# Prefetching the next block's input and first key tiles on the sync queue of the Perceiver layer kernel

A Trainium2 kernel in raw Bass, reviewed for correctness before it was run.

## The reference

~~~python
import numpy as np
import jax
import jax.numpy as jnp
def _softmax(x, axis=-1):
    return jax.nn.softmax(x, axis=axis)
def _gelu(x):
    return jax.nn.gelu(x, approximate=True)
def _silu(x):
    return jax.nn.silu(x)
def _sigmoid(x):
    return jax.nn.sigmoid(x)
def _layernorm(x, axis=-1, eps=1e-05):
    m = jnp.mean(x, axis=axis, keepdims=True)
    v = jnp.var(x, axis=axis, keepdims=True)
    return (x - m) / jnp.sqrt(v + eps)
def _scatter_add(tgt, idx, src, axis=0):
    return tgt.at[idx].add(src)
def _segment_sum(src, seg, n):
    return jax.ops.segment_sum(src, seg, n)
kernel_name = 'mk_perceiver_d1_seqx_r4_56fbec'
def setup_inputs(seed: int=0):
    np.random.seed(seed)
    _w = jnp.asarray
    def _rec_inputs():
        import jax
        import jax.numpy as jnp
        _rk = jax.random.key(seed)
        x = 7.22e-05 + 1 * jax.random.normal(jax.random.fold_in(_rk, 1), (128, 32, 256), jnp.float32)
        _lenS = 32 - jax.random.randint(jax.random.fold_in(_rk, 7), (128,), 0, max(1, 32 // 4) + 1, jnp.int32)
        _lenS2 = 257 - jax.random.randint(jax.random.fold_in(_rk, 8), (128,), 0, max(1, 257 // 4) + 1, jnp.int32)
        _ctx_1024P = jax.random.normal(jax.random.fold_in(_rk, 11), (128, 16, 256), jnp.float32)
        _ctx_1024c = jax.random.dirichlet(jax.random.fold_in(_rk, 511), 0.3 * jnp.ones((16,), jnp.float32), (128, 257))
        _ctx_1024t = jnp.einsum('bsk,bkd->bsd', _ctx_1024c, _ctx_1024P)
        _ctx_1024t = _ctx_1024t * jax.lax.rsqrt(jnp.mean(jnp.square(_ctx_1024t)) + 1e-12) * 0.953939
        ctx_1024 = 4.13588e-05 + 0.999923 * (_ctx_1024t + 0.3 * jax.random.normal(jax.random.fold_in(_rk, 611), (128, 257, 256), jnp.float32))
        return (x, ctx_1024)
    x, ctx_1024 = _rec_inputs()
    def _L0_xattn_setup():
        import jax, jax.numpy as jnp
        import numpy as np
        C = 256
        B, SQ, SKV = (4, 512, 512)
        key = jax.random.key(seed)
        ks = jax.random.split(key, 10)
        s = 1.0 / np.sqrt(C)
        return {'x': jax.random.normal(ks[0], (B, SQ, C), jnp.float32), 'content_embeddings': jax.random.normal(ks[1], (B, SKV, C), jnp.float32), 'Wq': jax.random.normal(ks[2], (C, C), jnp.float32) * s, 'bq': jnp.zeros((C,), jnp.float32), 'Wk': jax.random.normal(ks[3], (C, C), jnp.float32) * s, 'bk': jnp.zeros((C,), jnp.float32), 'Wv': jax.random.normal(ks[4], (C, C), jnp.float32) * s, 'bv': jnp.zeros((C,), jnp.float32), 'Wo': jax.random.normal(ks[5], (C, C), jnp.float32) * s, 'bo': jnp.zeros((C,), jnp.float32)}
    _L0_xattn_all = _L0_xattn_setup()
    _L0_xattn_in = {k: v for k, v in _L0_xattn_all.items() if k in ('Wq', 'bq', 'Wk', 'bk', 'Wv', 'bv', 'Wo', 'bo')}
    del _L0_xattn_all
    def _L0_attn_setup():
        import jax, jax.numpy as jnp
        import numpy as np
        B, L, D, DI, N, R = (2, 512, 256, 512, 16, 64)
        def _forward(x, in_w, in_b, conv_w, conv_b, x_proj_w, x_proj_b, dt_w, dt_b, A_log, D_param, out_w, out_b):
            b, l, d = x.shape
            di = in_w.shape[0]
            h = x @ in_w.T + in_b
            hc = jnp.transpose(h, (0, 2, 1))
            hc = jax.lax.conv_general_dilated(hc, conv_w, window_strides=(1,), padding=[(1, 1)], dimension_numbers=('NCH', 'OIH', 'NCH'), feature_group_count=di)
            hc = hc + conv_b[None, :, None]
            u = jax.nn.silu(jnp.transpose(hc, (0, 2, 1)))
            A = -jnp.exp(A_log)
            x_dbl = u @ x_proj_w.T + x_proj_b
            r = dt_w.shape[1]
            delta_lr, Bm = (x_dbl[..., :r], x_dbl[..., r:])
            delta = jax.nn.softplus(delta_lr @ dt_w.T + dt_b)
            deltaA = jnp.exp(jnp.einsum('bld,dn->bldn', delta, A))
            deltaBu = jnp.einsum('bld,bln->bldn', delta * u, Bm)
            def step(carry, inp):
                dA, dBu = inp
                carry = dA * carry + dBu
                return (carry, carry.sum(-1))
            init = jnp.zeros((b, di, A.shape[1]), dtype=deltaA.dtype)
            _, ys = jax.lax.scan(step, init, (jnp.swapaxes(deltaA, 0, 1), jnp.swapaxes(deltaBu, 0, 1)))
            y = jnp.swapaxes(ys, 0, 1) + u * D_param
            return y @ out_w.T + out_b
        key = jax.random.key(seed)
        ks = jax.random.split(key, 10)
        g = lambda k, shape, s: jax.random.normal(k, shape, dtype=jnp.float32) * s
        return {'x': g(ks[0], (B, L, D), 1.0), 'in_w': g(ks[1], (DI, D), 0.02), 'in_b': jnp.zeros((DI,), jnp.float32), 'conv_w': g(ks[2], (DI, 1, 3), 0.2), 'conv_b': jnp.zeros((DI,), jnp.float32), 'x_proj_w': g(ks[3], (R + N, DI), 0.02), 'x_proj_b': jnp.zeros((R + N,), jnp.float32), 'dt_w': g(ks[4], (DI, R), 0.02), 'dt_b': jnp.zeros((DI,), jnp.float32), 'A_log': g(ks[5], (DI, N), 1.0), 'D_param': g(ks[6], (DI,), 1.0), 'out_w': g(ks[7], (D, DI), 0.02), 'out_b': jnp.zeros((D,), jnp.float32)}
    _L0_attn_all = _L0_attn_setup()
    _L0_attn_in = {k: v for k, v in _L0_attn_all.items() if k in ('in_w', 'in_b', 'conv_w', 'conv_b', 'x_proj_w', 'x_proj_b', 'dt_w', 'dt_b', 'A_log', 'D_param', 'out_w', 'out_b')}
    del _L0_attn_all
    def _L0_ffn_setup():
        import jax, jax.numpy as jnp
        import numpy as np
        HIDDEN = 256
        INNER = 1024
        def _weight_quant(w):
            scale = 1.0 / jnp.clip(jnp.mean(jnp.abs(w)), 1e-05)
            wq = jnp.clip(jnp.round(w * scale), -1.0, 1.0) / scale
            return w + jax.lax.stop_gradient(wq - w)
        def _act_quant(x):
            scale = 127.0 / jnp.clip(jnp.max(jnp.abs(x), axis=-1, keepdims=True), 1e-05)
            xq = jnp.clip(jnp.round(x * scale), -128.0, 127.0) / scale
            return x + jax.lax.stop_gradient(xq - x)
        def _bitlinear(x, w):
            return jnp.einsum('bsi,oi->bso', _act_quant(x), _weight_quant(w))
        key = jax.random.key(seed)
        k0, k1, k2, k3 = jax.random.split(key, 4)
        x = jax.random.normal(k0, (4, 512, HIDDEN), dtype=jnp.float32)
        w_gate = jax.random.normal(k1, (INNER, HIDDEN), dtype=jnp.float32) / np.sqrt(HIDDEN)
        w_up = jax.random.normal(k2, (INNER, HIDDEN), dtype=jnp.float32) / np.sqrt(HIDDEN)
        w_down = jax.random.normal(k3, (HIDDEN, INNER), dtype=jnp.float32) / np.sqrt(INNER)
        return {'x': x, 'w_gate': w_gate, 'w_up': w_up, 'w_down': w_down}
    _L0_ffn_all = _L0_ffn_setup()
    _L0_ffn_in = {k: v for k, v in _L0_ffn_all.items() if k in ('w_gate', 'w_up', 'w_down')}
    del _L0_ffn_all
    return {'x': x, 'ctx_1024': ctx_1024, 'L0_xattn_Wq': _L0_xattn_in['Wq'], 'L0_xattn_bq': _L0_xattn_in['bq'], 'L0_xattn_Wk': _L0_xattn_in['Wk'], 'L0_xattn_bk': _L0_xattn_in['bk'], 'L0_xattn_Wv': _L0_xattn_in['Wv'], 'L0_xattn_bv': _L0_xattn_in['bv'], 'L0_xattn_Wo': _L0_xattn_in['Wo'], 'L0_xattn_bo': _L0_xattn_in['bo'], 'L0_attn_in_w': _L0_attn_in['in_w'], 'L0_attn_in_b': _L0_attn_in['in_b'], 'L0_attn_conv_w': _L0_attn_in['conv_w'], 'L0_attn_conv_b': _L0_attn_in['conv_b'], 'L0_attn_x_proj_w': _L0_attn_in['x_proj_w'], 'L0_attn_x_proj_b': _L0_attn_in['x_proj_b'], 'L0_attn_dt_w': _L0_attn_in['dt_w'], 'L0_attn_dt_b': _L0_attn_in['dt_b'], 'L0_attn_A_log': _L0_attn_in['A_log'], 'L0_attn_D_param': _L0_attn_in['D_param'], 'L0_attn_out_w': _L0_attn_in['out_w'], 'L0_attn_out_b': _L0_attn_in['out_b'], 'L0_ffn_w_gate': _L0_ffn_in['w_gate'], 'L0_ffn_w_up': _L0_ffn_in['w_up'], 'L0_ffn_w_down': _L0_ffn_in['w_down']}
def reference(x, ctx_1024, L0_xattn_Wq, L0_xattn_bq, L0_xattn_Wk, L0_xattn_bk, L0_xattn_Wv, L0_xattn_bv, L0_xattn_Wo, L0_xattn_bo, L0_attn_in_w, L0_attn_in_b, L0_attn_conv_w, L0_attn_conv_b, L0_attn_x_proj_w, L0_attn_x_proj_b, L0_attn_dt_w, L0_attn_dt_b, L0_attn_A_log, L0_attn_D_param, L0_attn_out_w, L0_attn_out_b, L0_ffn_w_gate, L0_ffn_w_up, L0_ffn_w_down):
    import jax
    import jax.numpy as jnp
    def _L0_xattn_ref(x, content_embeddings, Wq, bq, Wk, bk, Wv, bv, Wo, bo):
        import jax, jax.numpy as jnp
        import numpy as np
        C = 256
        B, SQ, SKV = (4, 512, 512)
        queries = x @ Wq.T + bq
        keys = content_embeddings @ Wk.T + bk
        values = content_embeddings @ Wv.T + bv
        scale = 1.0 / jnp.sqrt(jnp.asarray(C, x.dtype))
        scores = jnp.einsum('bqc,bkc->bqk', queries, keys) * scale
        attn = jax.nn.softmax(scores, axis=-1)
        attended = jnp.einsum('bqk,bkc->bqc', attn, values)
        out = x + attended
        return out @ Wo.T + bo
    def _L0_attn_ref(x, in_w, in_b, conv_w, conv_b, x_proj_w, x_proj_b, dt_w, dt_b, A_log, D_param, out_w, out_b):
        import jax, jax.numpy as jnp
        import numpy as np
        B, L, D, DI, N, R = (2, 512, 256, 512, 16, 64)
        def _forward(x, in_w, in_b, conv_w, conv_b, x_proj_w, x_proj_b, dt_w, dt_b, A_log, D_param, out_w, out_b):
            b, l, d = x.shape
            di = in_w.shape[0]
            h = x @ in_w.T + in_b
            hc = jnp.transpose(h, (0, 2, 1))
            hc = jax.lax.conv_general_dilated(hc, conv_w, window_strides=(1,), padding=[(1, 1)], dimension_numbers=('NCH', 'OIH', 'NCH'), feature_group_count=di)
            hc = hc + conv_b[None, :, None]
            u = jax.nn.silu(jnp.transpose(hc, (0, 2, 1)))
            A = -jnp.exp(A_log)
            x_dbl = u @ x_proj_w.T + x_proj_b
            r = dt_w.shape[1]
            delta_lr, Bm = (x_dbl[..., :r], x_dbl[..., r:])
            delta = jax.nn.softplus(delta_lr @ dt_w.T + dt_b)
            deltaA = jnp.exp(jnp.einsum('bld,dn->bldn', delta, A))
            deltaBu = jnp.einsum('bld,bln->bldn', delta * u, Bm)
            def step(carry, inp):
                dA, dBu = inp
                carry = dA * carry + dBu
                return (carry, carry.sum(-1))
            init = jnp.zeros((b, di, A.shape[1]), dtype=deltaA.dtype)
            _, ys = jax.lax.scan(step, init, (jnp.swapaxes(deltaA, 0, 1), jnp.swapaxes(deltaBu, 0, 1)))
            y = jnp.swapaxes(ys, 0, 1) + u * D_param
            return y @ out_w.T + out_b
        return _forward(x, in_w, in_b, conv_w, conv_b, x_proj_w, x_proj_b, dt_w, dt_b, A_log, D_param, out_w, out_b)
    def _L0_ffn_ref(x, w_gate, w_up, w_down):
        import jax, jax.numpy as jnp
        import numpy as np
        HIDDEN = 256
        INNER = 1024
        def _weight_quant(w):
            scale = 1.0 / jnp.clip(jnp.mean(jnp.abs(w)), 1e-05)
            wq = jnp.clip(jnp.round(w * scale), -1.0, 1.0) / scale
            return w + jax.lax.stop_gradient(wq - w)
        def _act_quant(x):
            scale = 127.0 / jnp.clip(jnp.max(jnp.abs(x), axis=-1, keepdims=True), 1e-05)
            xq = jnp.clip(jnp.round(x * scale), -128.0, 127.0) / scale
            return x + jax.lax.stop_gradient(xq - x)
        def _bitlinear(x, w):
            return jnp.einsum('bsi,oi->bso', _act_quant(x), _weight_quant(w))
        gate = jax.nn.silu(_bitlinear(x, w_gate))
        up = _bitlinear(x, w_up)
        return _bitlinear(gate * up, w_down)
    x = x + _L0_xattn_ref(_layernorm(x, axis=-1), ctx_1024, L0_xattn_Wq, L0_xattn_bq, L0_xattn_Wk, L0_xattn_bk, L0_xattn_Wv, L0_xattn_bv, L0_xattn_Wo, L0_xattn_bo)
    x = x + _L0_attn_ref(_layernorm(x, axis=-1), L0_attn_in_w, L0_attn_in_b, L0_attn_conv_w, L0_attn_conv_b, L0_attn_x_proj_w, L0_attn_x_proj_b, L0_attn_dt_w, L0_attn_dt_b, L0_attn_A_log, L0_attn_D_param, L0_attn_out_w, L0_attn_out_b)
    x = x + _L0_ffn_ref(_layernorm(x, axis=-1), L0_ffn_w_gate, L0_ffn_w_up, L0_ffn_w_down)
    return x
_drawn_inputs = setup_inputs
def setup_inputs(seed=0):
    import zlib
    import numpy as np
    out = dict(_drawn_inputs(seed))
    spreads = {'L0_xattn_bq': (0.0, 0.554),
     'L0_xattn_bk': (0.0, 0.8),
     'L0_xattn_bv': (0.0, 0.1),
     'L0_xattn_bo': (0.0, 0.1),
     'L0_attn_in_b': (0.0, 0.766),
     'L0_attn_conv_b': (0.0, 0.304),
     'L0_attn_x_proj_b': (0.0, 0.313),
     'L0_attn_dt_b': (0.0, 0.8),
     'L0_attn_out_b': (0.0, 0.1)}
    factors = {'L0_attn_x_proj_w': 8.0, 'L0_attn_dt_w': 8.0, 'L0_attn_A_log': 5.03}
    for name, (base, spread) in spreads.items():
        noise = np.random.default_rng([zlib.crc32(name.encode()), seed]).standard_normal(out[name].shape)
        drawn = base * np.exp(spread * noise) if base else spread * noise
        out[name] = jnp.asarray(drawn.astype(out[name].dtype))
    for name, factor in factors.items():
        out[name] = (out[name] * factor).astype(out[name].dtype)
    return out
~~~

## The kernel before

This version passed the check below.

Parts that the change does not touch are left out, as marked.

~~~python
import concourse.bass as bass
from concourse import mybir
from contextlib import ExitStack
SEQS, LEN, DIM, KEYS = 128, 32, 256, 257
INNER, STATES, RANK, HIDDEN = 512, 16, 64, 1024
P = 128
BLOCKS = 8
TOK = SEQS * LEN // BLOCKS
BSEQ = SEQS // BLOCKS
GROUPS = TOK // P
GSEQ = P // LEN
HALVES = DIM // P
TILES = INNER // P
KT = HIDDEN // P
CPT = 11
SLOTS = TILES * CPT
BG = 4
EPS = 1e-5
MAGIC = 12582912.0
SCALE = DIM ** -0.5
DROWS = RANK + 1
XROWS = DROWS + STATES
A, B, D, E = range(4)
KEY_LOADS = (("t", 0), ("t", 1), ("n", 0), ("t", 2), ("n", 1), ("t", 3), ("n", 2), ("n", 3))
RING = 8
PREP_P = 9
KB_AT = 260
Y_AT = 0
LEAD = {"scalar": 1, "gpsimd": 3, "vector": 0, "tensor": -1}
POST = [
# ... lines 31 to 51 left out
PRE = [
# ... lines 53 to 91 left out
LAST = [
# ... lines 93 to 113 left out
PREPARE = [
# ... lines 115 to 132 left out
SCAN = _scan_slots()
def state_buffer(odd, g):
    return (g + SLOTS % RING * odd) % RING
PAIRED = (2, 4, 6)
PAIR_LAG = 4
SUMS = [[k for k in range(CPT) if k + 2 * (k in PAIRED) == c] for c in range(CPT)]
SUM_SLOTS = [c for c in range(CPT) if SUMS[c]]
# ... lines 140 to 154 left out
AGENDA = _agenda(("prepare", PREPARE), ("post", POST), ("pre", PRE))
LAST_AGENDA = _agenda(("post", LAST))
def perceiver_layer(nc, t, out):
    f32, bf16 = mybir.dt.float32, mybir.dt.bfloat16
    ALU, ACT, AX = mybir.AluOpType, mybir.ActivationFunctionType, mybir.AxisListType
    ctx = ExitStack()
    with ctx:
        def sb(name, shape, dt=f32):
            return ctx.enter_context(nc.sbuf_tensor(name, shape, dt))
        per_block = {}
        def sem(name, per):
            s = ctx.enter_context(nc.semaphore(name))
# ... lines 167 to 175 left out
        ident = sb("ident", [P, P])
        own_seq = sb("own_seq", [P, GSEQ])
        qk_w = sb("qk_w", [P, HALVES, DIM])
        vo_w = sb("vo_w", [P, HALVES, DIM])
# ... lines 180 to 201 left out
        pw = sb("pw", [P, GROUPS])
        x_in = [sb(f"x_in{i}", [P, GROUPS, DIM]) for i in range(2)]
        res = sb("res", [P, GROUPS, DIM])
        u = [sb(f"u{i}", [P, TILES, TOK]) for i in range(2)]
# ... lines 206 to 208 left out
        state = [sb(f"state{i}", [P, 2, TOK]) for i in range(RING)]
        keys = [sb(f"keys{i}", [P, GSEQ * HALVES * KEYS]) for i in range(3)]
        keys_t = [keys[KEY_LOADS.index(("t", i)) % 3][:, :].rearrange("p (s h k) -> p s h k", s=GSEQ, h=HALVES)
                  for i in range(GROUPS)]
        keys_n = [keys[KEY_LOADS.index(("n", i)) % 3][:, 0:GSEQ * 2 * DIM]
                  .rearrange("p (s k d) -> p s k d", s=GSEQ, k=2) for i in range(GROUPS)]
        keys_l = [sb(f"keys_l{i}", [P, DIM]) for i in range(2)]
        xn_t = sb("xn_t", [P, HALVES, TOK])
        soft = sb("soft", [P, TILES, TOK])
# ... lines 218 to 220 left out
        probs = [sb(f"probs{i}", [P, KEYS]) for i in range(2)]
        p_last = sb("p_last", [P, GSEQ])
        p_t = sb("p_t", [P, 2, P])
        pl_t = sb("pl_t", [P, P])
# ... lines 225 to 252 left out
        acc = ctx.enter_context(nc.psum_tensor("acc", [P, TOK], f32))
        decay = ctx.enter_context(nc.psum_tensor("decay", [P, 3, BSEQ, LEN], f32))
        bank = ctx.enter_context(nc.psum_tensor("bank", [P, 4, TOK], f32))
# ... lines 256 to 283 left out
        zeroed = sem("zeroed", 0)
        x_loaded = sem("x_loaded", 16)
        keys_t_loaded = [sem(f"keys_t_loaded{i}", 32) for i in range(2)]
        keys_n_loaded = [sem(f"keys_n_loaded{i}", 64) for i in range(2)]
        b_stored = sem("b_stored", 16)
        b_loaded = [sem(f"b_loaded{i}", 16) for i in range(BG)]
        x1_stored = sem("x1_stored", 16)
        res_loaded = sem("res_loaded", 16)
        out_stored = sem("out_stored", 16)
# ... lines 293 to 297 left out
        rstd_ready = [sem(f"rstd_ready{k}", 1) for k in range(3)]
        xn_ready = [sem(f"xn_ready{k}", GROUPS) for k in range(3)]
        turned_done = [sem(f"turned_done{k}", HALVES) for k in range(2)]
        xn_t_ready = [sem(f"xn_t_ready{k}", HALVES) for k in range(2)]
        res_biased = [sem(f"res_biased{k}", 1) for k in range(2)]
        kb_ready = sem("kb_ready", GROUPS)
        q_done = sem("q_done", HALVES)
        q_ready = sem("q_ready", HALVES)
        scores_done = sem("scores_done", GROUPS)
        max_done = sem("max_done", GROUPS)
        nmax_done = sem("nmax_done", GROUPS)
        ebias_ready = sem("ebias_ready", GROUPS)
        probs_ready = sem("probs_ready", GROUPS)
        rsum_ready = sem("rsum_ready", GROUPS)
        p_last_ready = sem("p_last_ready", GROUPS)
        p_turned = sem("p_turned", GROUPS)
        p_t_ready = sem("p_t_ready", GROUPS)
        z_done = sem("z_done", GROUPS)
        z_ready = sem("z_ready", GROUPS)
        z_turned = sem("z_turned", GROUPS)
        z_t_ready = sem("z_t_ready", GROUPS)
        attn_done = sem("attn_done", 2)
        x1_ready = sem("x1_ready", 2)
        h_done = sem("h_done", TILES)
        h_ready = sem("h_ready", TILES)
        conv_done = sem("conv_done", 2 * TILES)
        tanh_done = sem("tanh_done", TILES)
        u_ready = sem("u_ready", TILES)
        xp_done = sem("xp_done", 1)
        x_dbl_ready = sem("x_dbl_ready", 1)
        dt_done = sem("dt_done", TILES)
        delta_ready = sem("delta_ready", TILES)
        w_done = sem("w_done", TILES)
        decay_ready = sem("decay_ready", SLOTS)
        input_ready = sem("input_ready", SLOTS)
        scan_done = sem("scan_done", SLOTS)
        paired = sem("paired", TILES * len(PAIRED))
        summed = sem("summed", TILES * len(SUM_SLOTS))
        y_ready = sem("y_ready", TILES)
        mixed = sem("mixed", 2)
        x2_ready = sem("x2_ready", 2)
        xmax_done = sem("xmax_done", 1)
        xclip_done = sem("xclip_done", 1)
        alphas_ready = sem("alphas_ready", 4)
        beta_ready = sem("beta_ready", GROUPS)
        x_scaled = sem("x_scaled", GROUPS)
        xq_turned = sem("xq_turned", HALVES)
        xq_t_ready = sem("xq_t_ready", HALVES)
        gate_done = sem("gate_done", 2 * GROUPS)
        up_done = sem("up_done", 2 * GROUPS)
        gate_tanh = sem("gate_tanh", 2 * GROUPS)
        gated = sem("gated", 2 * GROUPS)
        hid_ready = sem("hid_ready", 2 * GROUPS)
        hmax_done = sem("hmax_done", GROUPS)
        hclip_done = sem("hclip_done", GROUPS)
        hinv_done = sem("hinv_done", GROUPS)
        hscale_ready = sem("hscale_ready", GROUPS)
        h_scaled = sem("h_scaled", GROUPS)
        hq_turned = sem("hq_turned", 2 * GROUPS)
        hq_t_ready = sem("hq_t_ready", 2 * GROUPS)
        down_done = sem("down_done", GROUPS)
        out_ready = sem("out_ready", GROUPS)
        block = ctx.enter_context(nc.Block())
        def slots(engine, j, par, pre, scan, post):
            for step in range(2 * SLOTS):
                slot, second = divmod(step, 2)
                at = slot + LEAD[engine]
                if second and at < 0 and post:
                    yield "chunk", j - 2, at + SLOTS, par
                if second and 0 <= at < SLOTS and scan:
                    yield "chunk", j - 1, at, 1 - par
                if second and at >= SLOTS and pre:
                    yield "chunk", j, at - SLOTS, par
                for stage, part, g in (AGENDA if pre or scan else LAST_AGENDA)[step]:
                    if stage == "post" and post:
                        yield part, j - 2, g, par
                    if stage == "pre" and pre:
                        yield part, j, g, par
                    if stage == "prepare" and not scan and not post:
                        yield part, 0, g, par
        def ffn_banks(g, scan):
            return (A, B) if scan or g % 2 == 0 else (D, E)
        def phases(phase, eng):
            phase(0, 0, True, False, False)
            phase(1, 1, True, True, False)
            for j in range(2, BLOCKS):
                phase(j, j % 2, True, True, True)
            phase(BLOCKS, 0, False, True, True)
            phase(BLOCKS + 1, 1, False, False, True)
        @block.sync
        def _(sp):
            sp.dma_start(wq_s, t["Wq"]).then_inc(q_loaded, 16)
            sp.dma_start(wk_s, t["Wk"]).then_inc(q_loaded, 16)
            sp.dma_start(bias_s[:, 0, :], t["bq"]).then_inc(q_loaded, 16)
            sp.dma_start(bias_s[:, 1, :], t["bk"]).then_inc(q_loaded, 16)
            def load_mixer_weights():
                sp.dma_start(ob_row[:, :], t["out_b"].partition_broadcast(P)).then_inc(w_loaded, 16)
                sp.dma_start(cols[:, 0:MID, :], t["cols"]).then_inc(w_loaded, 16)
                sp.dma_start(neg_a[:, :, :], t["A_log"]).then_inc(w_loaded, 16)
                sp.dma_start(xp_b[:, :], t["x_proj_b"]).then_inc(w_loaded, 16)
                sp.dma_start(in_w[:, :, :], t["in_wT"]).then_inc(w_loaded, 16)
                sp.dma_start(xp_w[:, :, :], t["x_proj_wT"]).then_inc(w_loaded, 16)
                sp.dma_start(dt_w[:, :], t["dt_wT"]).then_inc(w_loaded, 16)
                sp.dma_start(out_w[:, :, :], t["out_wT"]).then_inc(w_loaded, 16)
            def load_ffn_weights():
                sp.dma_start(ffn_f[0], t["w_gateT"]).then_inc(f_loaded[0], 16)
                sp.dma_start(ffn_f[1], t["w_upT"]).then_inc(f_loaded[1], 16)
                sp.dma_start(ffn_f[2], t["w_downT0"]).then_inc(f_loaded[2], 16)
                sp.dma_start(ffn_f[3], t["w_downT1"]).then_inc(f_loaded[3], 16)
            def phase(j, par, pre, scan, post):
                def load_keys(k):
                    if k < 3:
                        reach(sp, z_done, j, 0)
                    else:
                        kind, g = KEY_LOADS[k - 3]
                        reach(sp, scores_done if kind == "t" else z_done, j, g + 1)
                    kind, g = KEY_LOADS[k]
                    if kind == "t":
                        sp.dma_start(keys_t[g], t["keys_t"][j * GROUPS + g]).then_inc(keys_t_loaded[g % 2], 16)
                    else:
                        sp.dma_start(keys_n[g], t["keys_n"][j * GROUPS + g]).then_inc(keys_n_loaded[g % 2], 16)
                        if j == 0:
                            sp.wait_ge(prep_p, PREP_P)
                        sp.dma_start(keys_l[g % 2][0:GSEQ, :], t["keys_l"][j * GROUPS + g])\
                            .then_inc(keys_n_loaded[g % 2], 16)
                if pre and scan:
                    reach(sp, x1_stored, j - 2, 16)
                    sp.dma_start(x_in[par][:, :, :], t["x"][j]).then_inc(x_loaded, 16)
                if post:
                    reach(sp, out_stored, j - 2, 0)
                    sp.dma_start(res[:, :, :], t["x1_scratch"][j - 2]).then_inc(res_loaded, 16)
                if pre:
                    for k in range(3):
                        load_keys(k)
                    if not scan:
                        load_mixer_weights()
                        load_ffn_weights()
                    for k in range(3, len(KEY_LOADS)):
                        load_keys(k)
                    reach(sp, res_biased[1], j, 1)
                    sp.dma_start(t["x1_scratch"][j], x_in[par][:, :, :]).then_inc(x1_stored, 16)
                    reach(sp, x_dbl_ready, j, 1)
                    reach(sp, b_loaded[BG - 1], j - 1, 16)
                    sp.dma_start(t["b_scratch"], x_dbl[DROWS:XROWS, :]).then_inc(b_stored, 16)
                if post:
                    reach(sp, out_ready, j - 2, GROUPS)
                    sp.dma_start(out[j - 2], res[:, :, :]).then_inc(out_stored, 16)
            phases(phase, sp)
            sp.wait_ge(out_stored, 16 * BLOCKS)
            sp.wait_ge(x1_stored, 16 * BLOCKS)
            sp.wait_ge(b_stored, 16 * BLOCKS)
        @block.gpsimd
        def _(pool):
            nc.gpsimd.memset(ones, 1.0).then_inc(prep_p, 1)
            nc.gpsimd.memset(eps4[:, :], EPS).then_inc(prep_p, 1)
            nc.gpsimd.memset(magic[:, :], MAGIC).then_inc(prep_p, 1)
            nc.gpsimd.memset(unmagic[:, :], -MAGIC).then_inc(prep_p, 1)
            nc.gpsimd.memset(neg1[:, :], -1.0).then_inc(prep_p, 1)
            nc.gpsimd.memset(pw[:, :], -0.5).then_inc(prep_p, 1)
            nc.gpsimd.memset(pl_t[:, :], 0.0).then_inc(prep_p, 1)
            for i in range(2):
                nc.gpsimd.memset(keys_l[i][:, :], 0.0).then_inc(prep_p, 1)
            pool.wait_ge(prep_p, PREP_P)
            def rsqrt(k, block_):
                reach(pool, moments_ready[k], block_, GROUPS)
                nc.gpsimd.tensor_tensor(ve[k][:, :], mv[k][:, :, 1], eps4[:, :], ALU.add).then_inc(var_ready[k], 1)
                nc.gpsimd.tensor_tensor(nm[k][:, :], mv[k][:, :, 0], neg1[:, :], ALU.mult).then_inc(nm_ready[k], 1)
                reach(pool, var_ready[k], block_, 1)
                nc.gpsimd.tensor_tensor(rstd[k][:, :], ve[k][:, :], pw[:, :], ALU.pow).then_inc(rstd_ready[k], 1)
                reach(pool, nm_ready[k], block_, 1)
                reach(pool, rstd_ready[k], block_, 1)
                nc.gpsimd.tensor_tensor(nmr[k][:, :], nm[k][:, :], rstd[k][:, :], ALU.mult).then_inc(nmr_ready[k], 1)
            def add_row(k, block_, x, row):
                nc.gpsimd.tensor_tensor(x[:, :, :], x[:, :, :], row[:, :].unsqueeze(1).to_broadcast((P, GROUPS, DIM)),
                                        ALU.add).then_inc(res_biased[k], 1)
            def quantise(i):
                to = (gate_q[:, :, :].rearrange("p h n -> p (h n)"), up_q[:, :, :].rearrange("p h n -> p (h n)"),
                      down_q[:, 0:KT // 2, :].rearrange("p k n -> p (k n)"),
                      down_q[:, KT // 2:KT, :].rearrange("p k n -> p (k n)"))[i]
                n = min(i, 2)
                pool.wait_ge(scales_ready, 1)
                nc.gpsimd.tensor_scalar(ffn_f[i], ffn_f[i], inv_s[:, n:n + 1], MAGIC, ALU.mult, ALU.add)\
                    .then_inc(quantising, 1)
                pool.wait_ge(quantising, 2 * i + 1)
                nc.gpsimd.tensor_scalar(ffn_f[i], ffn_f[i], -MAGIC, 1.0, ALU.add, ALU.mult).then_inc(quantising, 1)
                pool.wait_ge(quantising, 2 * i + 2)
                nc.gpsimd.tensor_scalar(to, ffn_f[i], 1.0, -1.0, ALU.min, ALU.max).then_inc(quantised, 1)
            def phase(j, par, pre, scan, post):
                for part, b, g, odd in slots("gpsimd", j, par, pre, scan, post):
                    if part == "chunk":
                        m, n, count, _ = SCAN[g]
                        if b == 0 and g == 0:
                            pool.wait_ge(quantised, 4)
                        if g % CPT == 0:
                            reach(pool, w_done, b, m + 1)
                        if m == 0:
                            for k in range(n * BG // STATES, (n + count - 1) * BG // STATES + 1):
                                reach(pool, b_loaded[k], b, 16)
                        user = g - RING
                        reach(pool, summed, *((b, sums_to(user)) if user >= 0 else (b - 1, sums_to(user + SLOTS))))
                        nc.gpsimd.tensor_tensor(
                            state[state_buffer(odd, g)][:, 0:count, :],
                            w[:, m, :].unsqueeze(1).to_broadcast((P, count, TOK)),
                            brep[:, n:n + count, :], ALU.mult).then_inc(input_ready, 1)
                        done = g - PAIR_LAG
                        if done >= 0 and done % CPT in PAIRED:
                            reach(pool, scan_done, b, done + 1)
                            s = state[state_buffer(odd, done)]
                            nc.gpsimd.tensor_tensor(s[:, 0, :], s[:, 0, :], s[:, 1, :], ALU.add).then_inc(paired, 1)
                    elif part == "rstd3":
                        rsqrt(2, b)
                    elif part == "rstd1":
                        rsqrt(0, b)
                    elif part == "rstd2":
                        rsqrt(1, b)
                    elif part == "add1":
                        reach(pool, xn_ready[0], b, GROUPS)
                        if b == 0:
                            pool.wait_ge(w_ready, 2)
                        add_row(0, b, x_in[par], vo_row)
                    elif part == "add2":
                        reach(pool, xn_ready[1], b, GROUPS)
                        add_row(1, b, x_in[par], ob_row)
                    elif part == "quantise":
                        quantise(g)
                    elif part == "mixer_weights":
                        pool.wait_ge(w_loaded, 16 * 8)
                    elif part == "times_u":
                        reach(pool, delta_ready, b, g + 1)
                        reach(pool, input_ready, b - 1, (g + 1) * CPT)
                        nc.gpsimd.tensor_tensor(w[:, g, :], delta[:, g, :], u[par][:, g, :], ALU.mult)\
                            .then_inc(w_done, 1)
            phases(phase, pool)
        @block.scalar
        def _(act):
            act.dma_start(x_in[0][:, :, :], t["x"][0]).then_inc(x_loaded, 16)
            act.dma_start(ident[:, :], t["ident"]).then_inc(a_loaded, 16)
            act.dma_start(own_seq[:, :], t["own_seq"]).then_inc(a_loaded, 16)
            act.dma_start(bias_s[:, 2, :], t["bv"]).then_inc(v_loaded, 16)
            act.dma_start(wv_s, t["Wv"]).then_inc(v_loaded, 16)
            act.dma_start(o_w[:, :, :], t["WoT"]).then_inc(v_loaded, 16)
            act.dma_start(vo_row[:, :], t["bo"].partition_broadcast(P)).then_inc(v_loaded, 16)
            act.wait_ge(prep_p, PREP_P)
            def phase(j, par, pre, scan, post):
                def normed(k, block_, x, to):
                    reach(act, nmr_ready[k], block_, 1)
                    for i in range(GROUPS):
                        nc.scalar.activation(to[:, i, :], x[:, i, :], ACT.Identity, bias=nmr[k][:, i:i + 1],
                                             scale=rstd[k][:, i:i + 1]).then_inc(xn_ready[k], 1)
                for part, b, g, odd in slots("scalar", j, par, pre, scan, post):
                    if part == "chunk":
                        m, n, count, to = SCAN[g]
# ... lines 550 to 579 left out
                    elif part == "tanh":
                        reach(act, gate_done, b, g + 1)
                        after(act, hid_ready, b, g - 1)
                        nc.scalar.activation(sg[g % 2][:, :], bank[:, ffn_banks(g // 2, scan)[0], :], ACT.Tanh,
                                             scale=ag[:, g // 2:g // 2 + 1]).then_inc(gate_tanh, 1)
                    elif part == "scale_h":
# ... lines 586 to 588 left out
                    elif part == "h_evac":
                        after(act, down_done, b, g)
                        for k in range(2):
                            reach(act, hq_turned, b, 2 * g + k + 1)
                            nc.scalar.activation(hq_t[:, k * KT // 2:(k + 1) * KT // 2, :].rearrange("p k t -> p (k t)"),
                                                 bank[:, ffn_banks(g, scan)[k], :], ACT.Identity,
                                                 bias=unmagic[:, 0:1]).then_inc(hq_t_ready, 1)
                    elif part == "xn1":
                        normed(0, b, x_in[par], xn)
                    elif part == "xn2":
                        normed(1, b, x_in[par], xn)
                    elif part in ("evac1", "evac2"):
                        k = int(part[-1]) - 1
# ... lines 602 to 623 left out
                    elif part == "p_evac":
                        reach(act, p_turned, b, g + 1)
                        after(act, z_done, b, g)
                        nc.scalar.activation(p_t[:, :, :].rearrange("p k q -> p (k q)"), bank[:, E, 0:2 * P], ACT.Copy)
                        nc.scalar.activation(pl_t[0:GSEQ, :], bank[0:GSEQ, E, 2 * P:3 * P], ACT.Copy)\
                            .then_inc(p_t_ready, 1)
                    elif part == "z_evac":
                        reach(act, z_done, b, g + 1)
                        reach(act, rsum_ready, b, g + 1)
                        after(act, z_turned, b, g)
# ... lines 634 to 660 left out
                    elif part == "b_load":
                        n = STATES // BG
                        if b == 0 and g == 0:
                            act.wait_ge(quantised, 4)
                        reach(act, b_stored, b, 16)
# ... lines 666 to 678 left out
        def _(dve):
# ... lines 680 to 725 left out
            def scales():
# ... lines 727 to 732 left out
                link(nc.vector.tensor_scalar(ffn_s[:, 2:3], ffn_s[:, 2:3], 1.0 / 127.0, None, ALU.mult))
            def phase(j, par, pre, scan, post):
                def stats(k, block_, x):
                    for i in range(GROUPS):
                        nc.vector.bn_stats(raw[k][:, i, :], x[:, i, :]).then_inc(stats_done[k], 1)
                    reach(dve, stats_done[k], block_, GROUPS)
                    nc.vector.memset(wait_v[:, :], 0.0)
                    for i in range(GROUPS):
                        nc.vector.bn_aggr(mv[k][:, i, :], raw[k][:, i, :]).then_inc(moments_ready[k], 1)
                def y(block_, odd, m):
                    reach(dve, summed, block_, (m + 1) * len(SUM_SLOTS))
                    nc.vector.scalar_tensor_tensor(u[odd][:, m, :], u[odd][:, m, :], cols[:, D_SKIP, m:m + 1],
                                                   acc[:, :], ALU.mult, ALU.add).then_inc(y_ready, 1)
                for part, b, g, odd in slots("vector", j, par, pre, scan, post):
                    if part == "chunk":
                        m, n, count, of = SCAN[g]
# ... lines 749 to 751 left out
                        nc.vector.tensor_tensor_scan(flat, decay[:, of:of + count, :, :].rearrange("p c q l -> p (c q l)"),
                                                     flat, 0.0, ALU.mult, ALU.add).then_inc(scan_done, 1)
                        if g % CPT == Y_AT and m:
                            y(b, odd, m - 1)
                    elif part == "qk":
# ... lines 757 to 791 left out
                    elif part == "gate":
                        reach(dve, gate_tanh, b, g + 1)
                        up_a = ffn_banks(g // 2, scan)[0]
                        nc.vector.scalar_tensor_tensor(sg[g % 2][:, :], sg[g % 2][:, :], 1.0, bank[:, up_a, :],
                                                       ALU.add, ALU.mult).then_inc(gated, 1)
                    elif part == "hidden":
                        reach(dve, gated, b, g + 1)
                        reach(dve, up_done, b, g + 1)
                        half = slice(g % 2 * TOK, (g % 2 + 1) * TOK)
                        up_b = ffn_banks(g // 2, scan)[1]
                        after(dve, hq_turned, b, 2 * (g // 2 - 1))
                        nc.vector.tensor_tensor(hid[g // 2 % 2][:, half], sg[g % 2][:, :], bank[:, up_b, :], ALU.mult)\
# ... lines 804 to 818 left out
                    elif part == "finish":
                        reach(dve, down_done, b, g + 1)
                        reach(dve, beta_ready, b, g + 1)
                        nc.vector.scalar_tensor_tensor(res[:, g, :], bank[:, ffn_banks(g, scan)[0], 0:DIM], beta[:, g:g + 1],
                                                       res[:, g, :], ALU.mult, ALU.add).then_inc(out_ready, 1)
                    elif part == "y_last":
                        y(b, par, TILES - 1)
                    elif part == "stats1":
                        reach(dve, x_loaded, b, 16)
                        stats(0, b, x_in[par])
                    elif part == "stats2":
                        reach(dve, x1_ready, b, 2)
                        stats(1, b, x_in[par])
                    elif part == "s_max":
                        reach(dve, scores_done, b, g + 1)
                        one = slice(g, g + 1)
                        nc.vector.tensor_scalar(kb[:, one], bank[:, D, KB_AT:KB_AT + 1], kb_const[:, 0:1], None, ALU.add)\
# ... lines 836 to 848 left out
                    elif part == "x1":
                        reach(dve, attn_done, b, g + 1)
                        if g == 0:
                            reach(dve, res_biased[0], b, 1)
                        r = x_in[par][:, 2 * g:2 * g + 2, :].rearrange("p g d -> p (g d)")
                        nc.vector.tensor_tensor(r, bank[:, (D, E)[g], :], r, ALU.add).then_inc(x1_ready, 1)
                    elif part == "conv":
# ... lines 856 to 869 left out
        def _(pe):
# ... lines 871 to 884 left out
            last.then_inc(prep_mm, 1)
            def phase(j, par, pre, scan, post):
                halves = turned = downs = 0
                def a_free(b):
# ... lines 889 to 891 left out
                def b_free(b):
                    after(pe, hid_ready, b, halves)
                    after(pe, hq_t_ready, b, 2 * turned)
                for part, b, g, odd in slots("tensor", j, par, pre, scan, post):
                    if part == "chunk":
                        m, c = divmod(g, CPT)
                        if c == 0:
                            reach(pe, y_ready, b, m)
                        for k in SUMS[c]:
                            s = m * CPT + k
                            if k in PAIRED:
                                reach(pe, paired, b, pairs_to(s))
                            else:
                                reach(pe, scan_done, b, s + 1)
                            for i in range(1 if k in PAIRED else SCAN[s][2]):
                                last = mm(acc[:, :], ident[:, :], state[state_buffer(odd, s)][:, i, :],
                                          k == 0 and i == 0, k == CPT - 1)
                        if SUMS[c]:
                            last.then_inc(summed, 1)
# ... lines 911 to 944 left out
                    elif part == "up":
                        if g == 0:
                            reach(pe, xq_t_ready, b, HALVES)
                        if b == 0 and g == 0:
                            pe.wait_ge(quantised, 4)
                        tok = slice(g // 2 * P, (g // 2 + 1) * P)
                        part_w = slice(g % 2 * TOK, (g % 2 + 1) * TOK)
                        to_a, to_b = ffn_banks(g // 2, scan)
                        if scan:
                            a_free(b)
                        elif g == 2:
                            reach(pe, delta_ready, b, TILES)
                        elif g % 2:
                            reach(pe, gated, b, g)
                        else:
                            after(pe, out_ready, b, g // 2 - 1)
                        for h in range(HALVES):
                            last = mm(bank[:, to_a, :], xq_t[:, h, tok], gate_q[:, h, part_w], h == 0, h == HALVES - 1)
                        last.then_inc(gate_done, 1)
                        if scan:
                            b_free(b)
                        elif g % 2:
                            reach(pe, hid_ready, b, g)
                        else:
                            after(pe, hq_t_ready, b, 2 * (g // 2 - 1))
                        for h in range(HALVES):
# ... lines 971 to 973 left out
                    elif part == "h_turn":
                        reach(pe, h_scaled, b, g + 1)
                        to = ffn_banks(g, scan)
                        if scan:
                            a_free(b)
                        for k in range(KT):
                            if k == KT // 2 and scan:
                                b_free(b)
                            last = nc.tensor.transpose(bank[:, to[2 * k // KT], k % (KT // 2) * P:(k % (KT // 2) + 1) * P],
# ... lines 983 to 986 left out
                    elif part == "down":
                        reach(pe, hq_t_ready, b, 2 * g + 2)
                        if scan:
                            a_free(b)
                        for k in range(KT):
                            last = mm(bank[:, ffn_banks(g, scan)[0], 0:DIM], hq_t[:, k, :], down_q[:, k, :],
                                      k == 0, k == KT - 1)
                        last.then_inc(down_done, 1)
                        downs += 1
                    elif part in ("turn1", "turn2"):
# ... lines 997 to 1000 left out
                        if k == 0:
                            reach(pe, delta_ready, b - 1, TILES)
                        else:
                            reach(pe, x1_ready, b, 2)
                        for h in range(HALVES):
# ... lines 1006 to 1018 left out
                    elif part == "score":
                        reach(pe, q_ready, b, HALVES)
                        reach(pe, keys_t_loaded[g % 2], b, 16 * (g // 2 + 1))
                        after(pe, probs_ready, b, g)
                        for d in range(HALVES):
                            mm(bank[:, D, KB_AT:KB_AT + 1], xn_t[:, d, g * P:(g + 1) * P], kb_col[:, d:d + 1],
                               d == 0, d == HALVES - 1)
                        for d in range(HALVES):
                            for i in range(GSEQ):
                                at = g * P + i * LEN
                                last = mm(bank[i * LEN:(i + 1) * LEN, D, 0:KEYS], q_t[:, d, at:at + LEN],
                                          keys_t[g][:, i, d, :], d == 0, d == HALVES - 1)
                        last.then_inc(scores_done, 1)
                    elif part == "p_turn":
                        reach(pe, p_last_ready, b, g + 1)
                        after(pe, z_t_ready, b, g)
                        for k in range(2):
                            nc.tensor.transpose(bank[:, E, k * P:(k + 1) * P], probs[g % 2][:, k * P:(k + 1) * P],
                                                ident[:, :])
                        nc.tensor.transpose(bank[0:GSEQ, E, 2 * P:3 * P], p_last[:, :], ident[:, :]).then_inc(p_turned, 1)
                    elif part == "attend":
                        reach(pe, p_t_ready, b, g + 1)
                        reach(pe, keys_n_loaded[g % 2], b, 32 * (g // 2 + 1))
                        mm(bank[:, E, 0:DIM], pl_t[:, :], keys_l[g % 2][:, :], True, False)
                        for k in range(2):
                            for i in range(GSEQ):
                                last = mm(bank[i * LEN:(i + 1) * LEN, E, 0:DIM], p_t[:, k, i * LEN:(i + 1) * LEN],
                                          keys_n[g][:, i, k, :], False, k == 1)
                        last.then_inc(z_done, 1)
                    elif part == "z_turn":
                        reach(pe, z_ready, b, g + 1)
# ... lines 1050 to 1083 left out
def _layouts(a):
    import numpy as np
    g = SEQS // GSEQ
    c = a["ctx_1024"].reshape(g, GSEQ, KEYS, DIM)
    def rows(m, parts):
        return m.reshape(parts, P, -1).transpose(1, 0, 2)
    def col(v):
        return v.reshape(TILES, P).T
    conv = a["L0_attn_conv_w"].reshape(INNER, 3)
    own = (np.arange(P)[:, None] // LEN == np.arange(GSEQ)[None, :]).astype(np.float32)
    down = rows(a["L0_ffn_w_down"].T, KT)
    return {
        "x": a["x"].reshape(BLOCKS, GROUPS, P, DIM).transpose(0, 2, 1, 3),
        "keys_t": c.reshape(g, GSEQ, KEYS, HALVES, P).transpose(0, 4, 1, 3, 2),
        "keys_n": c[:, :, 0:2 * P].reshape(g, GSEQ, 2, P, DIM).transpose(0, 3, 1, 2, 4),
        "keys_l": c[:, :, 2 * P],
        "ident": np.eye(P, dtype=np.float32),
        "own_seq": own,
# ... lines 1102 to 1117 left out
def kernel(**inputs):
# ... lines 1119 to 1124 left out
    t = {k: nc.dram_tensor(f"in_{k}", v.shape, mybir.dt.from_np(v.dtype), kind="ExternalInput").ap()
         for k, v in laid.items()}
    t["x1_scratch"] = nc.dram_tensor("x1_scratch", (BLOCKS, P, GROUPS, DIM), f32).ap()
    t["b_scratch"] = nc.dram_tensor("b_scratch", (STATES, TOK), f32).ap()
    out = nc.dram_tensor("out", (BLOCKS, P, GROUPS, DIM), f32, kind="ExternalOutput").ap()
    perceiver_layer(nc, t, out)
    r = run_bass_kernel_spmd(nc, [{f"in_{k}": v for k, v in laid.items()}], core_ids=[0])
    return r.results[0]["out"].reshape(BLOCKS, P, GROUPS, DIM).transpose(0, 2, 1, 3).reshape(SEQS, LEN, DIM)
~~~

## The change

The sync queue now fetches the next block's work while the current block is still in its attention stage. After the current block's key loads, phase `j` issues the load of `x` for block `j + 1` and that block's first three key tiles, so phase `j + 1` begins with data already on chip. `load_keys` takes the block as an argument, and one rule, wait for the load three places earlier, now covers both the loads inside a block and those that cross into the next block. Only block 0 still issues its first three key loads itself.

~~~diff
--- before.py
+++ after.py
@@ -404,37 +404,36 @@
                 sp.dma_start(ffn_f[1], t["w_upT"]).then_inc(f_loaded[1], 16)
                 sp.dma_start(ffn_f[2], t["w_downT0"]).then_inc(f_loaded[2], 16)
                 sp.dma_start(ffn_f[3], t["w_downT1"]).then_inc(f_loaded[3], 16)
             def phase(j, par, pre, scan, post):
-                def load_keys(k):
-                    if k < 3:
-                        reach(sp, z_done, j, 0)
-                    else:
-                        kind, g = KEY_LOADS[k - 3]
-                        reach(sp, scores_done if kind == "t" else z_done, j, g + 1)
+                def load_keys(block_, k):
+                    kind, g = KEY_LOADS[k - 3]
+                    reach(sp, scores_done if kind == "t" else z_done, block_ - (k < 3), g + 1)
                     kind, g = KEY_LOADS[k]
                     if kind == "t":
-                        sp.dma_start(keys_t[g], t["keys_t"][j * GROUPS + g]).then_inc(keys_t_loaded[g % 2], 16)
+                        sp.dma_start(keys_t[g], t["keys_t"][block_ * GROUPS + g]).then_inc(keys_t_loaded[g % 2], 16)
                     else:
-                        sp.dma_start(keys_n[g], t["keys_n"][j * GROUPS + g]).then_inc(keys_n_loaded[g % 2], 16)
-                        if j == 0:
+                        sp.dma_start(keys_n[g], t["keys_n"][block_ * GROUPS + g]).then_inc(keys_n_loaded[g % 2], 16)
+                        if block_ == 0:
                             sp.wait_ge(prep_p, PREP_P)
-                        sp.dma_start(keys_l[g % 2][0:GSEQ, :], t["keys_l"][j * GROUPS + g])\
+                        sp.dma_start(keys_l[g % 2][0:GSEQ, :], t["keys_l"][block_ * GROUPS + g])\
                             .then_inc(keys_n_loaded[g % 2], 16)
-                if pre and scan:
-                    reach(sp, x1_stored, j - 2, 16)
-                    sp.dma_start(x_in[par][:, :, :], t["x"][j]).then_inc(x_loaded, 16)
                 if post:
                     reach(sp, out_stored, j - 2, 0)
                     sp.dma_start(res[:, :, :], t["x1_scratch"][j - 2]).then_inc(res_loaded, 16)
                 if pre:
-                    for k in range(3):
-                        load_keys(k)
                     if not scan:
+                        for k in range(3):
+                            load_keys(j, k)
                         load_mixer_weights()
                         load_ffn_weights()
                     for k in range(3, len(KEY_LOADS)):
-                        load_keys(k)
+                        load_keys(j, k)
+                    if j + 1 < BLOCKS:
+                        reach(sp, x1_stored, j - 1, 16)
+                        sp.dma_start(x_in[1 - par][:, :, :], t["x"][j + 1]).then_inc(x_loaded, 16)
+                        for k in range(3):
+                            load_keys(j + 1, k)
                     reach(sp, res_biased[1], j, 1)
                     sp.dma_start(t["x1_scratch"][j], x_in[par][:, :, :]).then_inc(x1_stored, 16)
                     reach(sp, x_dbl_ready, j, 1)
                     reach(sp, b_loaded[BG - 1], j - 1, 16)
~~~

## The check

The check is the build for the chip, then a run in the instruction-level simulator with its race detector on. The run must end, and the outputs must be finite and agree with the reference within bounds. The ways it can end:

A. it passes
B. a data race: two accesses to the same memory (SBUF, PSUM or DRAM) that nothing orders, a PSUM bank conflict among them
C. a semaphore race: a wait that different increments can meet, or an increment or clear that is not ordered with a wait and can change what the wait sees
D. deadlock or hang: instructions wait on each other for ever, whether the build finds the cycle, the simulator stops, or the run times out
E. NaN or inf turns up in an output or on the way
F. wrong values: finite, but they differ from the reference by more than the check allows
G. a read of memory that was never written or still holds another tile's data, or an access out of bounds
H. the build refuses the kernel: no space, an operand or instruction that the hardware rules do not allow, or a check of the builder such as low-precision accumulation
I. the chip stops the program with an error

## The review, before the run

**Key buffers.** There are three buffers, and a load's buffer is its index in `KEY_LOADS` modulo 3. Both views take it from `keys[KEY_LOADS.index(...) % 3]`. The index restarts in every block, so the mapping is fixed:
- `keys[0]`: t0 (0), t2 (3), n2 (6)
- `keys[1]`: t1 (1), n1 (4), n3 (7)
- `keys[2]`: n0 (2), t3 (5)

For `k >= 3`, `KEY_LOADS[k - 3]` is the previous holder of the same buffer, so loads inside a block are guarded correctly.

For `k < 3` the index is negative and wraps over a list of 8. Since 8 is not a multiple of 3, the wrap lands on a different buffer:
- `k = 0` writes `keys[0]`, last held by n2. `KEY_LOADS[-3]` is t3, so the wait is `scores_done >= 4j + 4`. Release needs `z_done >= 4j + 3`.
- `k = 1` writes `keys[1]`, last held by n3. `KEY_LOADS[-2]` is n2, so the wait is `z_done >= 4j + 3`. Release needs `4j + 4`.
- `k = 2` writes `keys[2]`, last held by t3. `KEY_LOADS[-1]` is n3, so the wait is `z_done >= 4j + 4`. That is stronger than needed.

The old code waited `reach(sp, z_done, j, 0)`, all four attends of the previous block, which covered every case.

**Other orderings that might cover it.** Before the prefetch, the sync queue has waited for at most `z_done >= 4j + 2` (at `k = 7`, for n1). The `x1_stored` wait concerns block `j - 1`. The `res_biased[1]` wait, which would imply all attends are done, comes after the prefetch.

For `k = 1` the fault does not depend on the hidden agenda. The count `4j + 3` is raised by attend 2, and attend 3 then reads `keys_n[3]` in `keys[1]`. The t1 load of block `j + 1` may write those bytes at the same time. The only load semaphore that attend 3 waits on is `keys_n_loaded[1]`, which says nothing about t1.

For `k = 0`, the order of `KEY_LOADS` suggests that score 3 runs before attend 2, so t0 may overwrite n2 before it is read. The n2 DMA itself may still be in flight. The Trainium skill's page "DMA: Bandwidth & Descriptors" says two DMAs on one queue are not ordered in their writes, so queue order does not help.

This already happens in phase 0, with block 1's tiles over block 0's.

**`x_in`.** Block `j + 1` uses `x_in[1 - par]`, last used by block `j - 1`. The wait `reach(sp, x1_stored, j - 1, 16)` covers it: that store follows `res_biased[1]`, which follows the last normalisation and addition. Safe. The scalar queue loads block 0 and phases 0 to 6 load blocks 1 to 7, eight in all.

**Semaphore counts.** The load of `x` for `j + 1` follows `z_done >= 4j + 2`, so the `stats1` wait of block `j` has already passed. t0 and t1 of `j + 1` follow all four scores of block `j`, so both `keys_t_loaded` waits have passed. n0 follows all four attends, which covers `keys_n_loaded[0]` and `keys_l[0]`. Per-block totals stay 32 and 64. Safe.

**Block 0.** The waits use block -1 and give values of zero or less. `reach` already receives such values, as in `reach(sp, b_loaded[BG - 1], j - 1, 16)`. Safe.

**Deadlock.** The new waits need at most attend 3 of block `j`. The queue already waited later in the phase for `res_biased[1]`, which comes after that. The `res` load comes first and nothing before attend 3 needs a later sync DMA. Safe.

**Shapes, bounds, numerics.** The DRAM indices stop at block 7 through `j + 1 < BLOCKS`. Views and arithmetic are unchanged.

**Least trusted place.** `kind, g = KEY_LOADS[k - 3]` for `k` of 0 and 1.

A 3%, B 91%, C 1%, D 1%, E 0.5%, F 2%, G 1%, H 0.3%, I 0.2%

Forecast: B

## The result

The version failed with a data race.

~~~text
RaceCondition: Single-core race (core 0)
WRITE(keys0) without proper synchronization with prior op WRITE(keys0) that updates keys_n_loaded0 to 48, but this WRITE only waited on keys_n_loaded0 >= 32. Both are SDMA packets (numbered per (queue, engine) ring, over the whole run, in the order their producers registered them): prior is packets on HWDGE queue of SP (qSPDynamicHW) engines 0,1,2,3,4,5,6,7,8,9,10,11,12,13,14,15 (#24 on engine 0); current is packets on HWDGE queue of SP (qSPDynamicHW) engines 0,1,2,3,4,5,6,7,8,9,10,11,12,13,14,15 (#29 on engine 0): same ring (engine 0), but no packet from #24 up to (not including) #29 carries  [cut]
Prior Instruction I-82 :  SP DMACopy wait:S[scores_done]>=3 out=[dt.float32@keys0_set:[[2056, 128], [1, 2048]]] in=[dt.float32@in_keys_n_set+524288:[[2048, 128], [1, 2048]]] queue=qSPDynamicHW mode=Copy oob_is_err=True cce_op=AluOpType.bypass single_packet=False ant_dge_precooked=True  update:S[keys_n_loaded0]+=16
Current Instruction I-91 :  SP DMACopy wait:S[scores_done]>=4 out=[dt.float32@keys0_set:[[2056, 128], [1, 2056]]] in=[dt.float32@in_keys_t_set+1052672:[[2056, 128], [1, 2056]]] queue=qSPDynamicHW mode=Copy oob_is_err=True cce_op=AluOpType.bypass single_packet=False ant_dge_precooked=True  update:S[keys_t_loaded0]+=16
~~~

## The repair

A later version passed the same check. Against the failing version:

~~~diff
--- before.py
+++ after.py
@@ -400,19 +400,19 @@
                 sp.dma_start(dt_w[:, :], t["dt_wT"]).then_inc(w_loaded, 16)
                 sp.dma_start(out_w[:, :, :], t["out_wT"]).then_inc(w_loaded, 16)
             def load_ffn_weights():
                 sp.dma_start(ffn_f[0], t["w_gateT"]).then_inc(f_loaded[0], 16)
                 sp.dma_start(ffn_f[1], t["w_upT"]).then_inc(f_loaded[1], 16)
                 sp.dma_start(ffn_f[2], t["w_downT0"]).then_inc(f_loaded[2], 16)
                 sp.dma_start(ffn_f[3], t["w_downT1"]).then_inc(f_loaded[3], 16)
             def phase(j, par, pre, scan, post):
                 def load_keys(block_, k):
-                    kind, g = KEY_LOADS[k - 3]
+                    kind, g = KEY_LOADS[k - 3 if k >= 3 else max(range(k, len(KEY_LOADS), 3))]
                     reach(sp, scores_done if kind == "t" else z_done, block_ - (k < 3), g + 1)
                     kind, g = KEY_LOADS[k]
                     if kind == "t":
                         sp.dma_start(keys_t[g], t["keys_t"][block_ * GROUPS + g]).then_inc(keys_t_loaded[g % 2], 16)
                     else:
                         sp.dma_start(keys_n[g], t["keys_n"][block_ * GROUPS + g]).then_inc(keys_n_loaded[g % 2], 16)
                         if block_ == 0:
                             sp.wait_ge(prep_p, PREP_P)
                         sp.dma_start(keys_l[g % 2][0:GSEQ, :], t["keys_l"][block_ * GROUPS + g])\
~~~

## Why

The line at fault is `kind, g = KEY_LOADS[k - 3]`, now used for every `k`. Inside a block it names the load that last filled the same buffer. For `k` of 0, 1 and 2 it indexes from the end of an eight-entry list. The buffer is the index modulo 3, and 8 is not a multiple of 3, so the wrap names a load of another buffer.

For block 1's first load, `k = 0`, the target is `keys[0]`. Its holders in block 0 are entries 0, 3 and 6, the last being n2. `KEY_LOADS[-3]` is entry 5, t3, so the wait becomes `scores_done` at 4. That says score 3 has run, which is no statement about n2.

The message shows this pair:
- **Prior, I-82.** It reads `in_keys_n_set+524288`. One group of `keys_n` is 128·4·2·256 = 262144 elements, so this is n2 of block 0. Its wait, `S[scores_done]>=3`, is the one `k = 6` gets from entry 3.
- **Current, I-91.** It reads `in_keys_t_set+1052672`. One group of `keys_t` is 128·4·2·257 = 263168 elements, so this is group 4: t0 of block 1. Its wait is `S[scores_done]>=4`.

The values of `keys_n_loaded0` agree. The n0 load makes it 16, `keys_l[0]` makes it 32, and n2 adds 16 to reach 48. The sync queue's strongest evidence about it came from attend 0, which waits for 32; n3's load had waited for `z_done` at 2. Attend 2 waits for 64, but the new load waits for nothing that follows attend 2. So nothing shows that n2 had landed.

Issue order on the shared queue does not settle it, as the checker says. Four loads lie between the two: #24 is n2, then its `keys_l`, n3 and its `keys_l`, `x`, and #29 is t0.

The report also settles a point of the agenda. Had attend 2 stood before score 3 on the tensor queue, `scores_done` at 4 would have implied the wait for 64. It did not.

The repair changes one expression. For `k < 3` it picks `max(range(k, len(KEY_LOADS), 3))`, the last entry that uses the same buffer:
- `k = 0` gives entry 6, n2: `z_done` at 4b + 3 for previous block b.
- `k = 1` gives entry 7, n3: `z_done` at 4b + 4.
- `k = 2` gives entry 5, t3: `scores_done` at 4b + 4.

This is a cure. For `k = 0`, `z_done` at 3 in block 0 comes from the last matmul of attend 2, which waited until n2 had landed and then read it. That orders both the write against write and the read against the overwrite. The `k = 2` wait is weaker than before, but the queue has already passed the `z_done` wait of `k = 1`. That earlier wait also covers the `keys_l[0]` write that goes with n0.

The repair leaves the rest of the prefetch unchanged, and the repaired version passed with it: the early `x` load, its `x1_stored` wait, and the three key loads for `j + 1`. So moving the loads forward was not the fault.

The run stopped at the first pair. By the code, t1 for `k = 1` was also released too early: it waited for `z_done` at 4b + 3 while attend 3 still had n3 to read. No run shows that race by itself. The body of `reach` is not printed; its targets are inferred from the waits in the message.

## On a chip

It could do harm on a chip: n2 and the next block's t0 may land in `keys[0]` in either order, and t0 may overwrite n2 before attend 2 reads it, which would give wrong attention values with no error. This rests on the code and on the Trainium skill's "DMA: Bandwidth & Descriptors", which says that two DMAs on one queue are not ordered in their writes. Nothing shown tells how often the timing would go wrong.

## The review in hindsight

The review forecast B and named the line and the pair. The step that decided it was listing the holders of each buffer and then evaluating the negative indices: "Since 8 is not a multiple of 3, the wrap lands on a different buffer". It next looked for any other wait that could cover the gap, and found that the sync queue had reached only `z_done >= 4j + 2`.

For `k = 0` it gave the wait and the needed release that the run and the repair confirm: "the wait is `scores_done >= 4j + 4`. Release needs `z_done >= 4j + 3`." It also noted that "The n2 DMA itself may still be in flight", which is the write against write that the checker reported, and it refused queue order as an answer.

It leaned more on `k = 1`, because that case did not need the hidden agenda. The checker met `k = 0` first, which is simply the earlier load.

## What to carry to other kernels

When a ring's guard is carried across a loop boundary by a negative or modular index, check whether the list length is a multiple of the ring size; if it is not, and the buffer is the index modulo the ring size with the index restarting each trip, the wrapped entry belongs to another buffer. Write out, for each buffer, its last user in the old trip and compare it with the wait the index yields. A prefetch that replaces a coarse wait for everything must still wait for something that follows that last user, where that user is an instruction of another engine. Order of issue on one DMA queue does not order two writes to the same buffer.
